# A change to a kernel

A Trainium2 kernel in Tile for eight cores. Each change is traced through the code before it is run; then its result is given, and at the end why.

## The inputs

From the reference program:

~~~python
kernel_name = 'mk_prb_d1_jaxref_r4_a8c214'
_drawn_inputs = setup_float32
def setup_float32(seed: int=0):
    np.random.seed(seed)
    _w = jnp.asarray
    def _L0_attn_setup():
        import jax, jax.numpy as jnp
        import numpy as np
        LAMBDA_0 = 1.0
        EPS = 1e-06
        key = jax.random.key(0)
        ks = jax.random.split(key, 5)
        B, T, D, H = (4, 512, 256, 128)
        x = jax.random.normal(ks[0], (B, T, D), dtype=jnp.float32)
        Wq = jax.random.normal(ks[1], (H, D), dtype=jnp.float32) * D ** (-0.5)
        Wk = jax.random.normal(ks[2], (H, D), dtype=jnp.float32) * D ** (-0.5)
        Wv = jax.random.normal(ks[3], (H, D), dtype=jnp.float32) * D ** (-0.5)
        Wo = jax.random.normal(ks[4], (D, H), dtype=jnp.float32) * H ** (-0.5)
        bq = jnp.zeros((H,), jnp.float32)
        bk = jnp.zeros((H,), jnp.float32)
        bv = jnp.zeros((H,), jnp.float32)
        bo = jnp.zeros((D,), jnp.float32)
        return {'x': x, 'Wq': Wq, 'bq': bq, 'Wk': Wk, 'bk': bk, 'Wv': Wv, 'bv': bv, 'Wo': Wo, 'bo': bo}
    _L0_attn_in = _L0_attn_setup()
    def _L0_ffn_setup():
        import jax, jax.numpy as jnp
        import numpy as np
        IN_DIM = 256
        OUT_DIM = 256
        NUM_EXPERTS = 8
        TOP_K = 2
        key = jax.random.key(0)
        ks = jax.random.split(key, 5)
        s = 1.0 / np.sqrt(IN_DIM)
        x = jax.random.normal(ks[0], (4, 512, IN_DIM), dtype=jnp.float32)
        Wg = jax.random.uniform(ks[1], (IN_DIM, NUM_EXPERTS), jnp.float32, -s, s)
        bg = jnp.zeros((NUM_EXPERTS,), jnp.float32)
        We = jax.random.uniform(ks[2], (NUM_EXPERTS, OUT_DIM, IN_DIM), jnp.float32, -s, s)
        be = jax.random.uniform(ks[3], (NUM_EXPERTS, OUT_DIM), jnp.float32, -s, s)
        return {'x': x, 'Wg': Wg, 'bg': bg, 'We': We, 'be': be}
    _L0_ffn_in = _L0_ffn_setup()
    _d = {'L0_attn_x': _L0_attn_in['x'], 'L0_attn_Wq': _L0_attn_in['Wq'], 'L0_attn_bq': _L0_attn_in['bq'], 'L0_attn_Wk': _L0_attn_in['Wk'], 'L0_attn_bk': _L0_attn_in['bk'], 'L0_attn_Wv': _L0_attn_in['Wv'], 'L0_attn_bv': _L0_attn_in['bv'], 'L0_attn_Wo': _L0_attn_in['Wo'], 'L0_attn_bo': _L0_attn_in['bo'], 'L0_ffn_Wg': _L0_ffn_in['Wg'], 'L0_ffn_bg': _L0_ffn_in['bg'], 'L0_ffn_We': _L0_ffn_in['We'], 'L0_ffn_be': _L0_ffn_in['be']}
    _x0 = _d['L0_attn_x']
    _d['L0_attn_x'] = jax.random.normal(jax.random.fold_in(jax.random.key(0), 1), (4, 2048, 256), dtype=_x0.dtype)
    del _x0
    return _d
def setup_float32(seed=0):
    import zlib
    import numpy as np
    out = dict(_drawn_inputs(seed))
    spreads = {'L0_attn_bq': (0.0, 0.1),
     'L0_attn_bk': (0.0, 0.1),
     'L0_attn_bv': (0.0, 0.1),
     'L0_attn_bo': (0.0, 2.0),
     'L0_ffn_bg': (0.0, 2.0)}
    factors = {'L0_ffn_Wg': 8.0, 'L0_ffn_We': 8.0, 'L0_ffn_be': 191.986}
    for name, (base, spread) in spreads.items():
        noise = np.random.default_rng([zlib.crc32(name.encode()), seed]).standard_normal(out[name].shape)
        drawn = base * np.exp(spread * noise) if base else spread * noise
        out[name] = jnp.asarray(drawn.astype(out[name].dtype))
    for name, factor in factors.items():
        out[name] = (out[name] * factor).astype(out[name].dtype)
    return out
def setup_inputs():
    return {k: jnp.asarray(v).astype(jnp.bfloat16) for k, v in setup_float32(0).items()}
~~~

## The kernel

This version passes the check below.

~~~python
from concourse import mybir, bass
from concourse.libnrt import PhysicalAddress
from concourse.masks import make_identity, make_upper_triangular
from concourse.replica_groups import logical_to_physical_core_id, get_dma_mask_from_physical
import numpy as np
BF = mybir.dt.bfloat16
FH = mybir.dt.float16
F32 = mybir.dt.float32
U32 = mybir.dt.uint32
AL = mybir.AluOpType
AF = mybir.ActivationFunctionType
AX = mybir.AxisListType
E = mybir.EngineType
NT = 8
PIECES = [(0, 2), (2, 4), (4, 6), (6, 7), (7, 8)]
NPIECE = len(PIECES)
NS_STEPS = 5
S_MAX = 64.0
GROUPS = [(0, 2, 9, 7.2), (2, 5, 6, 3.0), (5, 8, 5, 1.9)]
WARM = 8
RES_MAX = 4e-4
TR_TOL = 0.15
ROB_S, ROB_NS = 2048.0, 8
ROB_A, ROB_K = 130.0, 46
T_SEQ = ["s0", "f3", "s1", "p0", "f2", "s2", "p1", "f2", "s0", "f2", "s1", "f2", "s0", "f2", "s1", "f2", "s0", "f2", "s2", "f2",
         "s0", "f2", "s1", "f2", "s0", "f2", "s2", "f2", "s0", "s0", "s1", "s2", "f12", "z0", "z1", "z2", "f2", "g6", "z3", "f2"]
def input_shard_spec():
    return {"L0_attn_x": (("core_a", "core_b"), "hbm", None),
            "L0_ffn_We": (("core_a", "core_b", "hbm"), None, None)}
def cheb_roots(K, a, b):
    k = np.arange(K)
    lam = (a + b) / 2 + (b - a) / 2 * np.cos(np.pi * (2 * k + 1) / (2 * K))
    last = max(lam)
    order, rem = [], [v for v in lam if v != last]
    gx = np.linspace(a, b, 400)
    cur = np.ones(400)
    while rem:
        best = min(rem, key=lambda l: np.max(np.abs(cur * (1 - gx / l))))
        rem.remove(best)
        order.append(best)
        cur = cur * (1 - gx / best)
    return [float(v) for v in order + [last]]
def ns_schedule(b, steps):
    c = 2.0 / (1.0 + b)
    lo = c
    scs = []
    for _ in range(steps):
        lo2 = 1 - (1 - lo) ** 2
        sc = 2.0 / (lo2 + 1.0)
        scs.append(sc)
        lo = lo2 * sc
    return c, scs
def kernel(tc, ins, outs):
    nc = tc.nc
    V, A, G, T = nc.vector, nc.scalar, nc.gpsimd, nc.tensor
    out = outs[0]
    x = ins["L0_attn_x"]
    xv = x[:, :, :].rearrange("b (n p) d -> p (b n) d", p=128)
    outv = out[:, :, :].rearrange("b (h n p) d -> (b h) p n d", h=2, p=128)
    gT_dram = nc.dram_tensor("gT_scratch", [8, NT * 128], FH)
    gams = [cheb_roots(K, 1.0, hi) for _, _, K, hi in GROUPS]
    c_ns, scs = ns_schedule(S_MAX, NS_STEPS)
    X0 = 512.0
    from contextlib import ExitStack
    with ExitStack() as es:
        P = es.enter_context(tc.sbuf_pool(name="sb", bufs=1))
        PN = es.enter_context(tc.psum_pool(name="pn", bufs=4))
        PW = es.enter_context(tc.psum_pool(name="pw", bufs=4))
        def sb(shape, dt, name):
            return P.tile(shape, dt, name=name)
        def pn(name, dt=F32, n=512):
            return PN.tile([128, n], dt, name=name, tag="n")
        def pw(name, dt=F32, n=512):
            return PW.tile([128, n], dt, name=name, tag="w")
        recv = sb([128, 8, NT, 256], BF, "recv")
        srecv = sb([128, 128], FH, "srecv")
        mrecv = sb([128, 256], BF, "mrecv")
        weT = sb([128, 8, 512], BF, "weT")
        osb = sb([128, NT, 256], BF, "osb")
        V.memset(srecv[:], 0.0)
        V.memset(mrecv[:], 0.0)
        cc = es.enter_context(tc.collective(
            replica_groups=[list(range(8))], shared_outs=[recv[:], srecv[:], mrecv[:], weT[:]], sems=3 + 2 * NPIECE))
        x_sb = sb([128, NT, 256], BF, "x_sb")
        wnat = sb([128, 3, 256], BF, "wnat")
        wo = sb([128, 2, 128], BF, "wo")
        brow = sb([128, 2, 128], BF, "brow")
        bv = sb([128, 1], BF, "bv")
        wg = sb([128, 2, 8], BF, "wg")
        bgb = sb([128, 8], BF, "bgb")
        be = sb([8, 256], BF, "be")
        beb = sb([128, 256], FH, "beb")
        bvo = sb([128, 256], FH, "bvo")
        gT = sb([128, NT, 128], FH, "gT")
        bo8 = sb([8, 256], BF, "bo8")
        we = sb([128, 2, 256], BF, "we")
        V.memset(brow[:], 0.0)
        A.preload_act_table_set("natural_log_exp_and_others")
        for i in range(4):
            nc.sync.dma_start(out=x_sb[:, 2 * i:2 * i + 2, :], in_=xv[:, 2 * i:2 * i + 2, :])
            if i == 1:
                nc.sync.dma_start(out=wnat[:, 0, :], in_=ins["L0_attn_Wk"][:, :])
        nc.sync.dma_start(out=brow[0:1, 0, :], in_=ins["L0_attn_bk"][:].unsqueeze(0))
        nc.sync.dma_start(out=wg[:], in_=ins["L0_ffn_Wg"][:, :].rearrange("(a p) e -> p a e", p=128))
        nc.sync.dma_start(out=bgb[:], in_=ins["L0_ffn_bg"][:].unsqueeze(0).to_broadcast([128, 8]))
        nc.sync.dma_start(out=wnat[:, 1, :], in_=ins["L0_attn_Wq"][:, :])
        nc.sync.dma_start(out=wo[:], in_=ins["L0_attn_Wo"][:, :].rearrange("(a p) h -> p a h", p=128))
        nc.sync.dma_start(out=wnat[:, 2, :], in_=ins["L0_attn_Wv"][:, :])
        nc.sync.dma_start(out=we[:], in_=ins["L0_ffn_We"][0, :, :].rearrange("(a p) i -> p a i", p=128))
        nc.sync.dma_start(out=brow[0:1, 1, :], in_=ins["L0_attn_bq"][:].unsqueeze(0))
        nc.sync.dma_start(out=bv[:], in_=ins["L0_attn_bv"][:].unsqueeze(1))
        nc.sync.dma_start(out=be[:], in_=ins["L0_ffn_be"][:, :])
        nc.sync.dma_start(out=bo8[:], in_=ins["L0_attn_bo"][:].unsqueeze(0).to_broadcast([8, 256]))
        warm = sb([128, 512], FH, "warm")
        acc = sb([128, 4], F32, "acc")
        lim = sb([1, 2, 4], F32, "lim")
        G.memset(acc[:], 0.0)
        G.memset(lim[:, 0, :], -1.0)
        G.memset(lim[:, 1, :], RES_MAX)
        G.memset(lim[:, 0, 3:4], 128.0 - TR_TOL)
        G.memset(lim[:, 1, 3:4], 128.0 + TR_TOL)
        ones32 = sb([128, 1], F32, "ones32")
        G.memset(ones32[:], 1.0)
        junk = sb([128, 3, 128], FH, "junk")
        junk2 = sb([128, 128], FH, "junk2")
        oks = sb([1, 2, 4], F32, "oks")
        okf = sb([1, 1], F32, "okf")
        oku = sb([1, 1], U32, "oku")
        ys7 = sb([128, 128], FH, "ys7")
        V.memset(warm[:], 0.0)
        epst = sb([128, 2], F32, "epst")
        V.memset(epst[:, 0:1], 1e-5)
        V.memset(epst[:, 1:2], 1e-19)
        ident = sb([128, 128], FH, "ident")
        make_identity(nc, ident[:])
        identb = sb([128, 128], BF, "identb")
        make_identity(nc, identb[:])
        ones = sb([128, 128], FH, "ones")
        V.memset(ones[:], 1.0)
        V.memset(beb[:], 0.0)
        V.memset(bvo[:], 0.0)
        V.memset(gT[:], 0.0)
        triu = sb([128, 128], FH, "triu")
        make_upper_triangular(nc, triu[:], val=1.0, diag=True)
        iota8 = sb([128, 8], F32, "iota8")
        G.iota(iota8[:], pattern=[[1, 8]], base=0, channel_multiplier=0, allow_small_or_imprecise_dtypes=True)
        im2 = sb([128, 128], FH, "im2")
        ix0 = sb([128, 128], FH, "ix0")
        idg = [sb([128, 128], FH, "idg%d" % gi) for gi in range(3)]
        scaled = [(im2[:], -2.0), (ix0[:], X0)]
        i1g, ig = [], []
        for gi, gam in enumerate(gams):
            i1g.append(sb([128, 128], FH, "i1g%d" % gi))
            ig.append(sb([128, len(gam), 128], FH, "ig%d" % gi))
            scaled.append((i1g[gi][:], 1.0 - gam[0]))
            scaled += [(ig[gi][:, k, :], gam[0] - gam[k]) for k in range(1, len(gam) - 1)]
        scaled += [(idg[gi][:], 1.0 / gam[0]) for gi, gam in enumerate(gams)]
        for i, (t, f) in enumerate(scaled):
            A.mul(t, ident[:], f) if i < 5 else G.tensor_scalar(t, ident[:], f, None, AL.mult)
        def bc(t, n, m=128):
            return t.unsqueeze(1).to_broadcast([128, n, m])
        def fl(t):
            return t.rearrange("p n t -> p (n t)")
        st = sb([128, NT, 6], F32, "st")
        mv = sb([128, NT, 2], F32, "mv")
        rstd = sb([128, NT], F32, "rstd")
        xn = sb([128, NT, 256], FH, "xn")
        xnT = sb([128, 2, NT, 128], FH, "xnT")
        wkT = sb([128, 2, 128], FH, "wkT")
        wqT = sb([128, 2, 128], FH, "wqT")
        wvoT = sb([128, 2, 256], FH, "wvoT")
        woT = sb([128, 256], BF, "woT")
        weM = sb([128, 2, 256], BF, "weM")
        q_ = sb([128, NT, 128], FH, "q_")
        u = sb([128, NT, 128], FH, "u")
        scr = sb([128, 4, 128], BF, "scr")
        ss = sb([128, NT], F32, "ss")
        kn = sb([128, NT], F32, "kn")
        rn = sb([128, NT], F32, "rn")
        vws = sb([128, NT, 256], BF, "vws")
        s_ = sb([128, NT], F32, "s_")
        ssum = sb([128, 128], FH, "ssum")
        b4 = sb([128, 128], FH, "b4")
        lg = sb([128, NT, 8], F32, "lg")
        with tc.manual_schedule(engines={E.PE, E.Activation, E.DVE}):
            pwm = pn("pwm")
            pk = [pn("pk0"), pn("pk1")]
            psum_s = pn("ps_s")
            def dummy(n):
                for _ in range(n):
                    T.matmul(pwm[:], lhsT=warm[:, 0:128], rhs=warm[:], start=True, stop=True)
            def stats(n):
                V.bn_stats(st[:, n, :], x_sb[:, n, :])
            def aggr(n):
                V.bn_aggr(mv[:, n, :], st[:, n, :])
            def rs(n0):
                A.activation(rstd[:, n0:n0 + 2], mv[:, n0:n0 + 2, 1], AF.Ln, bias=epst[:, 0:1], scale=1.0)
                A.activation(rstd[:, n0:n0 + 2], rstd[:, n0:n0 + 2], AF.Exp, scale=-0.5)
            def norm(n):
                V.tensor_scalar(xn[:, n, :], x_sb[:, n, :], mv[:, n, 0:1], rstd[:, n:n + 1], AL.subtract, AL.mult)
            def xtr(n0, eng):
                pt = pw("pt", FH, 1024)
                for i in range(2):
                    for c in range(2):
                        T.transpose(pt[:, (c * 2 + i) * 128:(c * 2 + i + 1) * 128], xn[:, n0 + i, c * 128:(c + 1) * 128], ident[:])
                (A.copy if eng is A else V.tensor_copy)(xnT[:, :, n0:n0 + 2, :], pt[:, 0:512].rearrange("p (c n t) -> p c n t", c=2, n=2))
            def kproj(n0):
                for n in (n0, n0 + 1):
                    for c in range(2):
                        T.matmul(pk[n // 4][:, (n % 4) * 128:(n % 4 + 1) * 128], lhsT=xnT[:, c, n, :], rhs=wkT[:, c, :], start=False, stop=(c == 1 and n % 4 == 3))
            def kbias(g):
                T.matmul(pk[g][:], lhsT=ones[:], rhs=brow[:, 0:1, :].to_broadcast([128, 4, 128]), start=True, stop=False)
            def pks(n):
                return pk[n // 4][:, (n % 4) * 128:(n % 4 + 1) * 128]
            def ksq(n, eng):
                if eng is A:
                    A.activation(scr[:, n % 4, :], pks(n), AF.Square, accum_out=ss[:, n:n + 1])
                else:
                    V.scalar_tensor_tensor(scr[:, n % 4, :], pks(n), 1.0, pks(n), AL.mult, AL.mult, accum_out=ss[:, n:n + 1])
            def knorm(g):
                sl = slice(4 * g, 4 * g + 4)
                A.activation(kn[:, sl], ss[:, sl], AF.Ln, bias=epst[:, 1:2], scale=1.0)
                A.activation(kn[:, sl], kn[:, sl], AF.Exp, scale=0.5)
            def krec(g):
                sl = slice(4 * g, 4 * g + 4)
                V.tensor_scalar(kn[:, sl], kn[:, sl], 1e-6, None, AL.add)
                V.reciprocal(rn[:, sl], kn[:, sl])
            def umul(n, eng):
                if eng is A:
                    A.mul(u[:, n, :], pks(n), rn[:, n:n + 1])
                else:
                    V.tensor_scalar(u[:, n, :], pks(n), rn[:, n:n + 1], None, AL.mult)
            def wetr():
                pt = pw("pte", BF, 1024)
                for c in range(2):
                    for a in range(2):
                        o = (c * 2 + a) * 128
                        T.transpose(pt[:, o:o + 128], we[:, a, c * 128:(c + 1) * 128], identb[:])
                return pt
            def utu(n, dst, first, last):
                T.matmul(dst[:, 0:128], lhsT=u[:, n, :], rhs=u[:, n, :], start=(n == first), stop=(n == last))
            def qproj(g):
                pq = pw("pq")
                T.matmul(pq[:], lhsT=ones[:], rhs=brow[:, 1:2, :].to_broadcast([128, 4, 128]), start=True, stop=False)
                for n in range(4 * g, 4 * g + 4):
                    for c in range(2):
                        T.matmul(pq[:, (n % 4) * 128:(n % 4 + 1) * 128], lhsT=xnT[:, c, n, :], rhs=wqT[:, c, :], start=False, stop=(c == 1 and n == 4 * g + 3))
                return pq
            def qev(g, pq):
                A.copy(fl(q_[:, 4 * g:4 * g + 4]), pq[:])
            def sdot(n):
                V.scalar_tensor_tensor(scr[:, n % 4, :], u[:, n, :], 1.0, q_[:, n, :], AL.mult, AL.mult, accum_out=s_[:, n:n + 1])
            def smul(g):
                sl = slice(4 * g, 4 * g + 4)
                V.tensor_tensor(s_[:, sl], s_[:, sl], kn[:, sl], AL.mult)
            def vproj(i, eng):
                pv = pw("pv")
                T.matmul(pv[:], lhsT=ones[:], rhs=bvo[:].unsqueeze(1).to_broadcast([128, 2, 256]), start=True, stop=False)
                for n in (2 * i, 2 * i + 1):
                    for c in range(2):
                        T.matmul(pv[:, (n % 2) * 256:(n % 2 + 1) * 256], lhsT=xnT[:, c, n, :], rhs=wvoT[:, c, :], start=False, stop=(c == 1 and n % 2 == 1))
                return pv
            def vev(i, pv):
                A.mul(vws[:, 2 * i, :], pv[:, 0:256], s_[:, 2 * i:2 * i + 1])
                V.tensor_scalar(vws[:, 2 * i + 1, :], pv[:, 256:512], s_[:, 2 * i + 1:2 * i + 2], None, AL.mult)
            mx = sb([128, NT, 8], F32, "mx")
            mi = sb([128, NT, 8], U32, "mi")
            mif = sb([128, NT, 2], F32, "mif")
            lg2 = sb([128, NT, 8], F32, "lg2")
            sel = sb([128, NT, 8], F32, "sel")
            sel2 = sb([128, NT, 8], F32, "sel2")
            ex = sb([128, NT, 8], F32, "ex")
            gs = sb([128, NT], F32, "gs")
            gate = sb([128, NT, 8], FH, "gate")
            dummy(WARM)
            stats(0)
            stats(1)
            stats(2)
            aggr(0)
            aggr(1)
            rs(0)
            stats(3)
            stats(4)
            aggr(2)
            aggr(3)
            rs(2)
            ptk = pw("ptk", BF, 1024)
            for c in range(2):
                T.transpose(ptk[:, c * 128:(c + 1) * 128], wnat[:, 0, c * 128:(c + 1) * 128], identb[:])
            norm(0)
            norm(1)
            V.tensor_copy(fl(wkT[:]), ptk[:, 0:256])
            xtr(0, A)
            kbias(0)
            kbias(1)
            stats(5)
            norm(2)
            norm(3)
            aggr(4)
            aggr(5)
            rs(4)
            xtr(2, A)
            kproj(0)
            dummy(2)
            stats(6)
            stats(7)
            aggr(6)
            aggr(7)
            rs(6)
            norm(4)
            norm(5)
            kproj(2)
            ptq = pw("ptq", BF, 1024)
            for c in range(2):
                T.transpose(ptq[:, c * 128:(c + 1) * 128], wnat[:, 1, c * 128:(c + 1) * 128], identb[:])
                T.transpose(ptq[:, (2 + c) * 128:(3 + c) * 128], wo[:, c, :], identb[:])
            norm(6)
            norm(7)
            ksq(0, A)
            ksq(1, A)
            xtr(4, A)
            pe_ = wetr()
            V.tensor_copy(fl(wqT[:]), ptq[:, 0:256])
            V.tensor_copy(woT[:], ptq[:, 256:512])
            ksq(2, A)
            ksq(3, A)
            knorm(0)
            xtr(6, V)
            kproj(4)
            pvo = pw("pvo")
            for c in range(2):
                T.matmul(pvo[:, c * 256:(c + 1) * 256], lhsT=wnat[:, 2, c * 128:(c + 1) * 128], rhs=woT[:], start=True, stop=True)
            kproj(6)
            pb = pn("pb")
            T.matmul(pb[0:1, 0:256], lhsT=bv[:], rhs=woT[:], start=True, stop=True)
            pl = pw("pl")
            for n in range(NT):
                for c in range(2):
                    T.matmul(pl[:, n * 8:(n + 1) * 8], lhsT=xnT[:, c, n, :], rhs=wg[:, c, :], start=(n == 0 and c == 0), stop=(n == NT - 1 and c == 1))
            V.tensor_copy(fl(weM[:]), pe_[:, 0:512])
            krec(0)
            for n in range(4):
                umul(n, V)
            for n in range(4, NT):
                ksq(n, A)
            knorm(1)
            V.tensor_tensor(lg[:], pl[:, 0:64].rearrange("p (n e) -> p n e", e=8), bc(bgb[:], NT, 8), AL.add)
            for n in range(4):
                V.max(mx[:, n, :], lg[:, n, :])
            qproj0 = qproj(0)
            for n in range(4):
                utu(n, psum_s, 0, NT - 1)
            dummy(1)
            krec(1)
            umul(4, V)
            umul(5, V)
            umul(6, A)
            umul(7, A)
            A.copy(fl(wvoT[:]), pvo[:])
            A.copy(bvo[0:1, :], pb[0:1, 0:256])
            qev(0, qproj0)
            qproj1 = qproj(1)
            for n in range(4, NT):
                utu(n, psum_s, 0, NT - 1)
            for n in range(4, NT):
                V.max(mx[:, n, :], lg[:, n, :])
            V.tensor_copy(ssum[:], psum_s[:, 0:128])
            V.tensor_tensor(lg2[:], lg[:], mx[:, :, 0:1].to_broadcast([128, NT, 8]), AL.subtract)
            for n in range(NT):
                V.max_index(mi[:, n, :], mx[:, n, :], lg[:, n, :])
            pu = pn("pu")
            for n in range(4):
                utu(n, pu, 0, 3)
            i8 = iota8[:].unsqueeze(1).to_broadcast([128, NT, 8])
            A.activation(ex[:], lg2[:], AF.Exp)
            A.copy(b4[:], pu[:, 0:128])
            qev(1, qproj1)
            v0 = vproj(0, A)
            v1 = vproj(1, A)
            V.tensor_copy(mif[:], mi[:, :, 0:2])
            for n in range(4):
                sdot(n)
            V.tensor_tensor(sel[:], i8, mif[:, :, 0:1].to_broadcast([128, NT, 8]), AL.is_equal)
            V.tensor_tensor(sel2[:], i8, mif[:, :, 1:2].to_broadcast([128, NT, 8]), AL.is_equal)
            smul(0)
        def half_send(dst, src, sem):
            for arm in tc.SwitchCoreId([E.Pool], n=128):
                pr = arm.logical ^ 1
                d = PhysicalAddress.from_phys(logical_to_physical_core_id(pr, arm.node_id_4), node_id=arm.node_id_4)
                if arm.logical % 2 == 0:
                    mask = get_dma_mask_from_physical(arm.pa.phys, d.phys)
                    cc.remote_dma(dst, src, remote_sem=sem, pid=d.pnc, routing_id=d.rid, dma_engine_mask=mask)
                else:
                    mask = get_dma_mask_from_physical(d.phys, arm.pa.phys)
                    cc.wait_inc(sem, bin(mask).count("1"), acquire=[dst])
        cc.remote_dma_broadcast_einops(weT[:], weM[:].rearrange("p c o -> p (c o)"), remote_sem=cc.sems[2 + 2 * NPIECE], repeat="R p f -> S p R f")
        cc.wait_inc(cc.sems[2 + 2 * NPIECE], 16, acquire=[weT[:]])
        half_send(srecv[:], ssum[:], cc.sems[0])
        uT = sb([128, NT, 128], FH, "uT")
        qT = sb([128, NT, 128], FH, "qT")
        YT = sb([128, NT, 128], FH, "YT")
        YQY = sb([128, NT, 2, 128], FH, "YQY")
        Am = sb([128, NT, 128], FH, "Am")
        XT = sb([128, NT, 128], FH, "XT")
        scT = sb([128, NT, 128], FH, "scT")
        Z = sb([128, NT, 128], FH, "Z")
        sbase = sb([128, 2, 128], FH, "sbase")
        msum = sb([128, 256], BF, "msum")
        mpf = sb([128, NT, 256], F32, "mpf")
        mpre = sb([128, NT, 256], BF, "mpre")
        gB = sb([128, 8, NT * 128], FH, "gB")
        xgs, pfs = {}, {}
        PB = {n: n0 for n0, n1 in PIECES for n in range(n0, n1)}
        def tr8(src):
            pt = pw("ptu", FH, 1024)
            for n in range(NT):
                T.transpose(pt[:, n * 128:(n + 1) * 128], src[:, n, :], ident[:])
            return pt
        def gating(n, eng):
            xgs[n] = P.tile([128, 2, 8, 128], FH, name="xg", tag="xg", bufs=8)
            for c in range(2):
                eng.tensor_tensor(xgs[n][:, c], xnT[:, c, n, :].unsqueeze(1).to_broadcast([128, 8, 128]), gB[:, :, n * 128:(n + 1) * 128], AL.mult)
        def pfo(n):
            return pfs[PB[n]][:, (n - PB[n]) * 256:(n - PB[n] + 1) * 256]
        def ffn_steps(n):
            if PB[n] == n:
                pfs[n] = pw("pf")
            T.matmul(pfo(n), lhsT=gT[:, n, :], rhs=beb[:], start=(PB[n] == n), stop=False)
            yield
            for c in range(2):
                for e in range(8):
                    T.matmul(pfo(n), lhsT=xgs[n][:, c, e, :], rhs=weT[:, e, c * 256:(c + 1) * 256], start=False, stop=False)
                    yield
            done.append(n)
        done = []
        def all_ffn(tiles):
            for n in tiles:
                yield from ffn_steps(n)
        def fill(it, m):
            for _ in range(m):
                if next(it, 1) is not None:
                    return
        def local_out(n):
            T.matmul(pfo(n), lhsT=scT[:, n, :], rhs=vws[:, n, :], start=False, stop=False)
            T.matmul(pfo(n), lhsT=qT[:, n, :], rhs=mpre[:, n, :] if n else mrecv[:], start=False, stop=(PB.get(n + 1) != PB[n]))
        def zpair(i):
            pz = pn("pz")
            for j in range(2):
                n = 2 * i + j
                T.matmul(pz[:, j * 256:(j + 1) * 256], lhsT=XT[:, n, :], rhs=YQY[:, n, :, :].rearrange("p a t -> p (a t)"), start=(j == 0), stop=(j == 1))
            return pz
        def zev(i, pz):
            pzv = pz[:].rearrange("p (n a t) -> p n a t", n=2, a=2)
            A.copy(Z[:, 2 * i:2 * i + 2, :], pzv[:, :, 1, :])
            V.tensor_tensor(scT[:, 2 * i:2 * i + 2, :], pzv[:, :, 0, :], bc(triu[:], 2), AL.mult)
        def robust():
            c0, sc = ns_schedule(ROB_S, ROB_NS)
            gam = cheb_roots(ROB_K, 1.0, ROB_A)
            def t32(name, bufs=1, n=4):
                return P.tile([128, n, 128], F32, name=name, tag=name, bufs=bufs)
            id32 = t32("id32", n=1)
            V.tensor_copy(id32[:, 0, :], ident[:])
            for g in range(2):
                n0 = 4 * g
                ps = pn("rS")
                T.matmul(ps[:], lhsT=ident[:], rhs=bc(sbase[:, g, :], 4), start=True, stop=False)
                for c in range(3):
                    T.matmul(ps[:, (c + 1) * 128:512], lhsT=u[:, n0 + c, :], rhs=bc(u[:, n0 + c, :], 3 - c), start=False, stop=(c == 2))
                Y = t32("rY", 2)
                V.tensor_scalar(fl(Y[:]), ps[:], c0, None, AL.mult)
                X = t32("rX", 2)
                V.scalar_tensor_tensor(X[:], Y[:], -0.5, bc(id32[:, 0, :], 4), AL.mult, AL.add)
                V.tensor_scalar(fl(X[:]), fl(X[:]), 2.0 * c0 * sc[0], None, AL.mult)
                for k in range(ROB_NS):
                    if k:
                        px = pn("rpx")
                        for j in range(4):
                            T.matmul(px[:, j * 128:(j + 1) * 128], lhsT=Y[:, j, :], rhs=X[:, j, :], start=(j == 0), stop=(j == 3))
                        X2 = t32("rX", 2)
                        V.scalar_tensor_tensor(fl(X2[:]), px[:], -0.5, fl(X[:]), AL.mult, AL.add)
                        V.tensor_scalar(fl(X2[:]), fl(X2[:]), 2.0 * sc[k], None, AL.mult)
                        X = X2
                    if k < ROB_NS - 1:
                        py = pn("rpy")
                        for j in range(4):
                            T.matmul(py[:, j * 128:(j + 1) * 128], lhsT=Y[:, j, :], rhs=Y[:, j, :], start=(j == 0), stop=(j == 3))
                        Y2 = t32("rY", 2)
                        V.scalar_tensor_tensor(fl(Y2[:]), py[:], -0.5, fl(Y[:]), AL.mult, AL.add)
                        V.tensor_scalar(fl(Y2[:]), fl(Y2[:]), 2.0 * sc[k], None, AL.mult)
                        Y = Y2
                uT32 = t32("ruT")
                V.tensor_copy(fl(uT32[:]), fl(uT[:, n0:n0 + 4, :]))
                YT32 = t32("rYT")
                p = pn("rp")
                for j in range(4):
                    T.matmul(p[:, j * 128:(j + 1) * 128], lhsT=X[:, j, :], rhs=uT32[:, j, :], start=(j == 0), stop=(j == 3))
                V.tensor_copy(fl(YT32[:]), p[:])
                A.copy(fl(YT[:, n0:n0 + 4, :]), fl(YT32[:]))
                p = pn("rp")
                for j in range(4):
                    T.matmul(p[:, j * 128:(j + 1) * 128], lhsT=uT32[:, j, :], rhs=X[:, j, :], start=(j == 0), stop=(j == 3))
                A.copy(YQY[:, n0:n0 + 4, 1, :], p[:].rearrange("p (n t) -> p n t", n=4))
                p = pn("rp")
                for j in range(4):
                    T.matmul(p[:, j * 128:(j + 1) * 128], lhsT=YT[:, n0 + j, :], rhs=qT[:, n0 + j, :], start=(j == 0), stop=(j == 3))
                A.copy(YQY[:, n0:n0 + 4, 0, :], p[:].rearrange("p (n t) -> p n t", n=4))
                A32 = t32("rA")
                p = pn("rp")
                for j in range(4):
                    T.matmul(p[:, j * 128:(j + 1) * 128], lhsT=uT32[:, j, :], rhs=YT32[:, j, :], start=(j == 0), stop=(j == 3))
                V.tensor_tensor(A32[:], p[:].rearrange("p (n t) -> p n t", n=4), bc(id32[:, 0, :], 4), AL.add)
                R = t32("rR", 2)
                V.tensor_scalar(R[:], bc(id32[:, 0, :], 4), 1.0 / gam[0], None, AL.mult)
                X32 = t32("rXT")
                V.tensor_copy(fl(X32[:]), fl(R[:]))
                for k in range(1, ROB_K):
                    p = pn("rp")
                    for j in range(4):
                        T.matmul(p[:, j * 128:(j + 1) * 128], lhsT=A32[:, j, :], rhs=R[:, j, :], start=(j == 0), stop=(j == 3))
                    R2 = t32("rR", 2)
                    V.scalar_tensor_tensor(fl(R2[:]), fl(R[:]), gam[k - 1], p[:], AL.mult, AL.subtract)
                    V.scalar_tensor_tensor(R2[:], R2[:], 1.0 / gam[k], bc(triu[:], 4), AL.mult, AL.mult)
                    R = R2
                    V.tensor_tensor(fl(X32[:]), fl(X32[:]), fl(R[:]), AL.add)
                V.tensor_copy(fl(XT[:, n0:n0 + 4, :]), fl(X32[:]))
                for i in (2 * g, 2 * g + 1):
                    zev(i, zpair(i))
            pm = pn("rpm")
            for n in range(NT):
                T.matmul(pm[:, 0:256], lhsT=Z[:, n, :], rhs=vws[:, n, :], start=(n == 0), stop=(n == NT - 1))
            A.copy(msum[:], pm[:, 0:256])
        with tc.manual_schedule(engines={E.PE, E.Activation, E.DVE}):
            V.tensor_tensor(sbase[:, 0, :], srecv[:], ident[:], AL.add)
            V.tensor_tensor(sbase[:, 1, :], sbase[:, 0, :], b4[:], AL.add)
            V.tensor_tensor(sel[:], sel[:], sel2[:], AL.add)
            v2 = vproj(2, A)
            Xs, Ys, pss = [], [], []
            for g in range(2):
                ps = pn("psS")
                T.matmul(ps[:], lhsT=ident[:], rhs=bc(sbase[:, g, :], 4), start=True, stop=False)
                for c in range(3):
                    T.matmul(ps[:, (c + 1) * 128:512], lhsT=u[:, 4 * g + c, :], rhs=bc(u[:, 4 * g + c, :], 3 - c), start=False, stop=(c == 2))
                pss.append(ps)
            V.tensor_tensor(ex[:], ex[:], sel[:], AL.mult)
            V.tensor_reduce(gs[:], ex[:], AX.X, AL.add)
            V.reciprocal(gs[:], gs[:])
            V.tensor_tensor(gate[:], ex[:], gs[:].unsqueeze(2).to_broadcast([128, NT, 8]), AL.mult)
            pgt = pn("pgt", FH, 1024)
            for n in range(NT):
                T.transpose(pgt[0:8, n * 128:(n + 1) * 128], gate[:, n, :], ident[:])
            vev(0, v0)
            for g in range(2):
                Y = P.tile([128, 4, 128], FH, name="Y%d" % g, tag="Y%d" % g, bufs=2)
                A.activation(fl(Y[:]), pss[g][:], AF.Copy, scale=c_ns)
                Ys.append(Y)
            A.copy(ys7[:], Ys[1][:, 3, :])
            V.tensor_copy(fl(gT[0:8]), pgt[0:8, :])
            for g in range(2):
                X = P.tile([128, 4, 128], FH, name="X%d" % g, tag="X%d" % g, bufs=2)
                V.scalar_tensor_tensor(X[:], Ys[g][:], -0.5 * X0, bc(ix0[:], 4), AL.mult, AL.add)
                Xs.append(X)
            ptu = tr8(u)
            pscale = c_ns / X0
            for k in range(NS_STEPS):
                for g in range(2):
                    X, Y = Xs[g], Ys[g]
                    if k < NS_STEPS - 1:
                        py = pn("py")
                        T.matmul(py[:], lhsT=im2[:], rhs=fl(Y[:]), start=True, stop=False)
                        for j in range(4):
                            T.matmul(py[:, j * 128:(j + 1) * 128], lhsT=Y[:, j, :], rhs=Y[:, j, :], start=False, stop=(j == 3))
                        Y2 = P.tile([128, 4, 128], FH, name="Y%d" % g, tag="Y%d" % g, bufs=2)
                        A.activation(fl(Y2[:]), py[:], AF.Copy, scale=-scs[k])
                        Ys[g] = Y2
                    if k > 0:
                        px = pn("px")
                        for j in range(4):
                            T.matmul(px[:, j * 128:(j + 1) * 128], lhsT=Y[:, j, :], rhs=X[:, j, :], start=(j == 0), stop=(j == 3))
                        X2 = P.tile([128, 4, 128], FH, name="X%d" % g, tag="X%d" % g, bufs=2)
                        V.scalar_tensor_tensor(fl(X2[:]), px[:], -0.5, fl(X[:]), AL.mult, AL.add)
                        Xs[g] = X2
                if k == 0:
                    vev(1, v1)
                    for n in range(4, NT):
                        sdot(n)
                    smul(1)
                    nc.sync.dma_start(out=gT_dram[:, :], in_=fl(gT[0:8]))
                    for i in range(4):
                        nc.sync.dma_start(out=gB[:, :, i * 256:(i + 1) * 256],
                                          in_=gT_dram[:, i * 256:(i + 1) * 256].unsqueeze(0).to_broadcast([128, 8, 256]))
                    V.tensor_tensor(beb[0:8, :], be[:], bo8[:], AL.add)
                    for n in (0, 2, 3, 4, 5):
                        gating(n, G)
                if k == 1:
                    A.copy(fl(uT[:]), ptu[:])
                    vev(2, v2)
                    v3 = vproj(3, A)
                if k == 2:
                    vev(3, v3)
                    ptq2 = tr8(q_)
                if k == 3:
                    A.copy(fl(qT[:]), ptq2[:])
                pscale *= 2.0 * scs[k]
            V.scalar_tensor_tensor(junk2[:], Xs[1][:, 3, :], pscale / c_ns, ys7[:], AL.mult, AL.mult, accum_out=acc[:, 3:4])
            gating(1, V)
            ff = all_ffn(range(NT))
            Rs = {}
            fill(ff, 4)
            for g in range(2):
                X = Xs[g]
                py = pn("pyt")
                for j in range(4):
                    T.matmul(py[:, j * 128:(j + 1) * 128], lhsT=X[:, j, :], rhs=uT[:, 4 * g + j, :], start=(j == 0), stop=(j == 3))
                A.activation(fl(YT[:, 4 * g:4 * g + 4, :]), py[:], AF.Copy, scale=pscale)
                fill(ff, 3)
            for gi, (c0, c1, K, hi) in enumerate(GROUPS):
                m = c1 - c0
                gam = gams[gi]
                pa = pn("pa")
                T.matmul(pa[:, 0:m * 128], lhsT=ident[:], rhs=bc(i1g[gi][:], m), start=True, stop=False)
                for j in range(m):
                    T.matmul(pa[:, j * 128:(j + 1) * 128], lhsT=uT[:, c0 + j, :], rhs=YT[:, c0 + j, :], start=False, stop=(j == m - 1))
                R = P.tile([128, m, 128], FH, name="R%d" % gi, tag="R%d" % gi, bufs=5)
                V.scalar_tensor_tensor(R[:], pa[:, 0:m * 128].rearrange("p (n t) -> p n t", n=m), -1.0 / (gam[0] * gam[1]), bc(triu[:], m), AL.mult, AL.mult)
                Rs[gi] = R
                A.copy(fl(Am[:, c0:c1, :]), pa[:, 0:m * 128])
            yq = []
            for g in range(2):
                p1 = pw("p1")
                for j in range(4):
                    T.matmul(p1[:, j * 128:(j + 1) * 128], lhsT=uT[:, 4 * g + j, :], rhs=Xs[g][:, j, :], start=(j == 0), stop=(j == 3))
                yq.append(lambda g=g, p1=p1: A.activation(YQY[:, 4 * g:4 * g + 4, 1, :], p1[:].rearrange("p (n t) -> p n t", n=4), AF.Copy, scale=pscale))
            def p2mm(g):
                p2 = pn("p2")
                for j in range(4):
                    n = 4 * g + j
                    T.matmul(p2[:, j * 128:(j + 1) * 128], lhsT=YT[:, n, :], rhs=qT[:, n, :], start=(j == 0), stop=(j == 3))
                yq.append(lambda: A.copy(YQY[:, 4 * g:4 * g + 4, 0, :], p2[:].rearrange("p (n t) -> p n t", n=4)))
            kk = [1, 1, 1]
            def step(gi):
                c0, c1, K, hi = GROUPS[gi]
                m = c1 - c0
                gam = gams[gi]
                R = Rs[gi]
                k = kk[gi]
                kk[gi] += 1
                if k < K - 1:
                    pr = pn("pr")
                    T.matmul(pr[:, 0:m * 128], lhsT=ig[gi][:, k, :], rhs=fl(R[:]), start=True, stop=False)
                    for j in range(m):
                        T.matmul(pr[:, j * 128:(j + 1) * 128], lhsT=Am[:, c0 + j, :], rhs=R[:, j, :], start=False, stop=(j == m - 1))
                    R2 = P.tile([128, m, 128], FH, name="R%d" % gi, tag="R%d" % gi, bufs=5)
                    V.scalar_tensor_tensor(R2[:], pr[:, 0:m * 128].rearrange("p (n t) -> p n t", n=m), -1.0 / gam[k + 1], bc(triu[:], m), AL.mult, AL.mult)
                    Rs[gi] = R2
                    if k == K - 2:
                        A.activation(junk[:, 0:m, :], R2[:], AF.Square, accum_out=acc[:, gi:gi + 1])
                V.tensor_tensor(XT[:, c0:c1, :], bc(idg[gi][:], m) if k == 1 else XT[:, c0:c1, :], R[:], AL.add)
            for yv in yq[:2]:
                yv()
            for ev in T_SEQ:
                op, i = ev[0], int(ev[1:])
                if op == "s":
                    step(i)
                elif op == "f":
                    fill(ff, i)
                elif op == "p":
                    p2mm(i)
                    yq[2 + i]()
                elif op == "g":
                    gating(i, V)
                else:
                    zev(i, zpair(i))
            pm = pn("pm")
            for n in range(NT):
                T.matmul(pm[:, 0:256], lhsT=Z[:, n, :], rhs=vws[:, n, :], start=(n == 0), stop=(n == NT - 1))
            A.copy(msum[:], pm[:, 0:256])
            pc = pn("pc")
            T.matmul(pc[0:1, 0:4], lhsT=ones32[:], rhs=acc[:], start=True, stop=True)
            V.tensor_tensor(oks[:, 0, :], pc[0:1, 0:4], lim[:, 0, :], AL.is_ge)
            V.tensor_tensor(oks[:, 1, :], pc[0:1, 0:4], lim[:, 1, :], AL.is_le)
            V.tensor_reduce(okf[:], oks[:].rearrange("p a b -> p (a b)"), AX.X, AL.min)
            V.tensor_copy(oku[:], okf[:])
        ok = nc.values_load(oku[0:1, 0:1], engines=[E.PE, E.Activation, E.DVE], min_val=0, max_val=1,
                            skip_runtime_bounds_check_because="the value is a minimum of comparison results")
        with tc.If(ok == 0):
            robust()
        half_send(mrecv[:], msum[:], cc.sems[1])
        def sources(par):
            return [r for r in range(1, 8) if r % 2 == par]
        def total(par):
            n = 0
            for r in sources(par):
                n += bin(get_dma_mask_from_physical(logical_to_physical_core_id(r, 0), logical_to_physical_core_id(0, 0))).count("1")
            return n
        def collect(p, par):
            n0, n1 = PIECES[p]
            cc.wait_inc(cc.sems[2 + 2 * p + par], total(par), acquire=[recv[:, r, n0:n1] for r in sources(par)])
            f = 2 - par
            for n in range(n0, n1):
                nc.sync.dma_start(out=outv[f:8:2][:, :, n].rearrange("r p d -> p r d"), in_=recv[:, f:8:2, n])
        order = [[(p, 0), (p, 1)] for p in range(NPIECE)]
        with tc.manual_schedule(engines={E.PE, E.Activation, E.DVE}):
            pmms = []
            for i in range(4):
                pmm = pn("pmm")
                for n in (2 * i, 2 * i + 1):
                    if n < NT - 1:
                        T.matmul(pmm[:, (n % 2) * 256:(n % 2 + 1) * 256], lhsT=Z[:, n, :], rhs=vws[:, n, :], start=True, stop=True)
                pmms.append(pmm)
            def prefix(n):
                d = pmms[(n - 1) // 2][:, ((n - 1) % 2) * 256:((n - 1) % 2 + 1) * 256]
                V.tensor_tensor(mpf[:, n, :], d, mrecv[:] if n == 1 else mpf[:, n - 1, :], AL.add)
                A.copy(mpre[:, n, :], mpf[:, n, :])
            prefix(1)
            prefix(2)
            prefix(3)
            for p, (n0, n1) in enumerate(PIECES):
                while n1 - 1 not in done:
                    fill(ff, 1)
                if p == 0:
                    fill(ff, 12)
                for n in range(n0, n1):
                    local_out(n)
                pb_ = pfs[PB[n0]]
                V.tensor_tensor(fl(osb[:, n0:n1]), pb_[:, 0:256 * (n1 - n0)], fl(x_sb[:, n0:n1]), AL.add)
                if p == 0:
                    for n in (4, 5, 6, 7):
                        prefix(n)
                    gating(7, V)
                for arm in tc.SwitchCoreId([E.Pool, E.SP], n=128):
                    rank = arm.logical % 8
                    if rank:
                        d = PhysicalAddress.from_phys(logical_to_physical_core_id(arm.logical - rank, arm.node_id_4), node_id=arm.node_id_4)
                        mask = get_dma_mask_from_physical(arm.pa.phys, d.phys)
                        cc.remote_dma(recv[:, rank, n0:n1], osb[:, n0:n1], remote_sem=cc.sems[2 + 2 * p + rank % 2], pid=d.pnc, routing_id=d.rid, dma_engine_mask=mask)
                    else:
                        for pp, par in order[p]:
                            collect(pp, par)
                nc.gpsimd.dma_start(out=outv[0][:, n0:n1], in_=osb[:, n0:n1])
~~~

## The check

Each version is built for the chip and then run in the instruction-level simulator with its race detector on. The run must end, and the outputs must be finite and agree with the reference within bounds. A version can fail by a data race, a semaphore race, a deadlock, NaN or inf, wrong values, a read of memory that it has not written, or a refusal by the build. The simulator fills memory that was never written with NaN and refuses most reads of bytes that still belong to an earlier tile. Tile gives a tile its slot at its first write; tiles of one tag take their slots in the order in which the code first writes them, while other ready work may be reordered; a deadlock over slots is found when the kernel is built.

## Change 1, to the kernel above

~~~diff
--- before.py
+++ after.py
@@ -20,8 +20,8 @@
 WARM = 8
 RES_MAX = 4e-4
 TR_TOL = 0.15
-ROB_S, ROB_NS = 2048.0, 8
-ROB_A, ROB_K = 130.0, 46
+ROB_S, ROB_NS = 2048.0, 15
+ROB_A, ROB_K = 130.0, 64
 T_SEQ = ["s0", "f3", "s1", "p0", "f2", "s2", "p1", "f2", "s0", "f2", "s1", "f2", "s0", "f2", "s1", "f2", "s0", "f2", "s2", "f2",
          "s0", "f2", "s1", "f2", "s0", "f2", "s2", "f2", "s0", "s0", "s1", "s2", "f12", "z0", "z1", "z2", "f2", "g6", "z3", "f2"]
 def input_shard_spec():
@@ -417,7 +417,7 @@
                 T.transpose(pt[:, n * 128:(n + 1) * 128], src[:, n, :], ident[:])
             return pt
         def gating(n, eng):
-            xgs[n] = P.tile([128, 2, 8, 128], FH, name="xg", tag="xg", bufs=8)
+            xgs[n] = P.tile([128, 2, 8, 128], FH, name="xg", tag="xg", bufs=5)
             for c in range(2):
                 eng.tensor_tensor(xgs[n][:, c], xnT[:, c, n, :].unsqueeze(1).to_broadcast([128, 8, 128]), gB[:, :, n * 128:(n + 1) * 128], AL.mult)
         def pfo(n):
@@ -454,77 +454,64 @@
             A.copy(Z[:, 2 * i:2 * i + 2, :], pzv[:, :, 1, :])
             V.tensor_tensor(scT[:, 2 * i:2 * i + 2, :], pzv[:, :, 0, :], bc(triu[:], 2), AL.mult)
         def robust():
-            c0, sc = ns_schedule(ROB_S, ROB_NS)
-            gam = cheb_roots(ROB_K, 1.0, ROB_A)
-            def t32(name, bufs=1, n=4):
-                return P.tile([128, n, 128], F32, name=name, tag=name, bufs=bufs)
-            id32 = t32("id32", n=1)
-            V.tensor_copy(id32[:, 0, :], ident[:])
-            for g in range(2):
-                n0 = 4 * g
+            c0 = 2.0 / (1.0 + ROB_S)
+            al = 4.0 / (ROB_A ** 0.5 + 1.0) ** 2
+            bt = ((ROB_A ** 0.5 - 1.0) / (ROB_A ** 0.5 + 1.0)) ** 2
+            H = range(2)
+            def t32(name, n=4):
+                return [P.tile([128, n, 128], F32, name="%s%d" % (name, g)) for g in H]
+            def quad(name, lhs, rhs):
+                p = pn(name)
+                for j in range(4):
+                    T.matmul(p[:, j * 128:(j + 1) * 128], lhsT=lhs[:, j, :], rhs=rhs[:, j, :], start=(j == 0), stop=(j == 3))
+                return p
+            def v4(p):
+                return p[:].rearrange("p (n t) -> p n t", n=4)
+            id32 = P.tile([128, 128], F32, name="id32")
+            V.tensor_copy(id32[:], ident[:])
+            spare = [mpf[:, 2 * i:2 * i + 2, :].rearrange("p a (b t) -> p (a b) t", b=2) for i in range(4)]
+            Y, X, B = spare[0:2], t32("rX"), spare[2:4]
+            for g in H:
                 ps = pn("rS")
                 T.matmul(ps[:], lhsT=ident[:], rhs=bc(sbase[:, g, :], 4), start=True, stop=False)
                 for c in range(3):
-                    T.matmul(ps[:, (c + 1) * 128:512], lhsT=u[:, n0 + c, :], rhs=bc(u[:, n0 + c, :], 3 - c), start=False, stop=(c == 2))
-                Y = t32("rY", 2)
-                V.tensor_scalar(fl(Y[:]), ps[:], c0, None, AL.mult)
-                X = t32("rX", 2)
-                V.scalar_tensor_tensor(X[:], Y[:], -0.5, bc(id32[:, 0, :], 4), AL.mult, AL.add)
-                V.tensor_scalar(fl(X[:]), fl(X[:]), 2.0 * c0 * sc[0], None, AL.mult)
-                for k in range(ROB_NS):
-                    if k:
-                        px = pn("rpx")
-                        for j in range(4):
-                            T.matmul(px[:, j * 128:(j + 1) * 128], lhsT=Y[:, j, :], rhs=X[:, j, :], start=(j == 0), stop=(j == 3))
-                        X2 = t32("rX", 2)
-                        V.scalar_tensor_tensor(fl(X2[:]), px[:], -0.5, fl(X[:]), AL.mult, AL.add)
-                        V.tensor_scalar(fl(X2[:]), fl(X2[:]), 2.0 * sc[k], None, AL.mult)
-                        X = X2
-                    if k < ROB_NS - 1:
-                        py = pn("rpy")
-                        for j in range(4):
-                            T.matmul(py[:, j * 128:(j + 1) * 128], lhsT=Y[:, j, :], rhs=Y[:, j, :], start=(j == 0), stop=(j == 3))
-                        Y2 = t32("rY", 2)
-                        V.scalar_tensor_tensor(fl(Y2[:]), py[:], -0.5, fl(Y[:]), AL.mult, AL.add)
-                        V.tensor_scalar(fl(Y2[:]), fl(Y2[:]), 2.0 * sc[k], None, AL.mult)
-                        Y = Y2
-                uT32 = t32("ruT")
-                V.tensor_copy(fl(uT32[:]), fl(uT[:, n0:n0 + 4, :]))
-                YT32 = t32("rYT")
-                p = pn("rp")
-                for j in range(4):
-                    T.matmul(p[:, j * 128:(j + 1) * 128], lhsT=X[:, j, :], rhs=uT32[:, j, :], start=(j == 0), stop=(j == 3))
-                V.tensor_copy(fl(YT32[:]), p[:])
-                A.copy(fl(YT[:, n0:n0 + 4, :]), fl(YT32[:]))
-                p = pn("rp")
-                for j in range(4):
-                    T.matmul(p[:, j * 128:(j + 1) * 128], lhsT=uT32[:, j, :], rhs=X[:, j, :], start=(j == 0), stop=(j == 3))
-                A.copy(YQY[:, n0:n0 + 4, 1, :], p[:].rearrange("p (n t) -> p n t", n=4))
-                p = pn("rp")
-                for j in range(4):
-                    T.matmul(p[:, j * 128:(j + 1) * 128], lhsT=YT[:, n0 + j, :], rhs=qT[:, n0 + j, :], start=(j == 0), stop=(j == 3))
-                A.copy(YQY[:, n0:n0 + 4, 0, :], p[:].rearrange("p (n t) -> p n t", n=4))
-                A32 = t32("rA")
-                p = pn("rp")
-                for j in range(4):
-                    T.matmul(p[:, j * 128:(j + 1) * 128], lhsT=uT32[:, j, :], rhs=YT32[:, j, :], start=(j == 0), stop=(j == 3))
-                V.tensor_tensor(A32[:], p[:].rearrange("p (n t) -> p n t", n=4), bc(id32[:, 0, :], 4), AL.add)
-                R = t32("rR", 2)
-                V.tensor_scalar(R[:], bc(id32[:, 0, :], 4), 1.0 / gam[0], None, AL.mult)
-                X32 = t32("rXT")
-                V.tensor_copy(fl(X32[:]), fl(R[:]))
-                for k in range(1, ROB_K):
-                    p = pn("rp")
-                    for j in range(4):
-                        T.matmul(p[:, j * 128:(j + 1) * 128], lhsT=A32[:, j, :], rhs=R[:, j, :], start=(j == 0), stop=(j == 3))
-                    R2 = t32("rR", 2)
-                    V.scalar_tensor_tensor(fl(R2[:]), fl(R[:]), gam[k - 1], p[:], AL.mult, AL.subtract)
-                    V.scalar_tensor_tensor(R2[:], R2[:], 1.0 / gam[k], bc(triu[:], 4), AL.mult, AL.mult)
-                    R = R2
-                    V.tensor_tensor(fl(X32[:]), fl(X32[:]), fl(R[:]), AL.add)
-                V.tensor_copy(fl(XT[:, n0:n0 + 4, :]), fl(X32[:]))
-                for i in (2 * g, 2 * g + 1):
-                    zev(i, zpair(i))
+                    T.matmul(ps[:, (c + 1) * 128:512], lhsT=u[:, 4 * g + c, :], rhs=bc(u[:, 4 * g + c, :], 3 - c), start=False, stop=(c == 2))
+                V.tensor_scalar(fl(Y[g][:]), ps[:], c0, None, AL.mult)
+                V.tensor_scalar(X[g][:], bc(id32[:], 4), c0, None, AL.mult)
+            with tc.For_i(0, ROB_NS, 1):
+                for g in H:
+                    px = quad("rpx", Y[g], X[g])
+                    py = quad("rpy", Y[g], Y[g])
+                    V.scalar_tensor_tensor(fl(X[g][:]), fl(X[g][:]), 2.0, px[:], AL.mult, AL.subtract)
+                    V.scalar_tensor_tensor(fl(Y[g][:]), fl(Y[g][:]), 2.0, py[:], AL.mult, AL.subtract)
+            D, R, Q = t32("rD"), t32("rR"), Y
+            for g in H:
+                n0 = 4 * g
+                V.tensor_copy(fl(R[g][:]), fl(uT[:, n0:n0 + 4, :]))
+                p = quad("rp", X[g], R[g])
+                V.tensor_copy(fl(D[g][:]), p[:])
+                A.copy(fl(YT[:, n0:n0 + 4, :]), fl(D[g][:]))
+                p = quad("rp", R[g], X[g])
+                A.copy(YQY[:, n0:n0 + 4, 1, :], v4(p))
+                p = quad("rp", YT[:, n0:n0 + 4], qT[:, n0:n0 + 4])
+                A.copy(YQY[:, n0:n0 + 4, 0, :], v4(p))
+                p = quad("rp", R[g], D[g])
+                V.tensor_tensor(B[g][:], v4(p), bc(id32[:], 4), AL.add)
+                V.memset(X[g][:], 0.0)
+                V.memset(D[g][:], 0.0)
+                V.tensor_copy(R[g][:], bc(id32[:], 4))
+            with tc.For_i(0, ROB_K, 1):
+                for g in H:
+                    V.tensor_scalar(Q[g][:], R[g][:], al, None, AL.mult)
+                    V.scalar_tensor_tensor(D[g][:], D[g][:], bt, Q[g][:], AL.mult, AL.add)
+                    V.tensor_tensor(X[g][:], X[g][:], D[g][:], AL.add)
+                    p = quad("rp", B[g], D[g])
+                    V.tensor_tensor(Q[g][:], v4(p), bc(triu[:], 4), AL.mult)
+                    V.tensor_tensor(R[g][:], R[g][:], Q[g][:], AL.subtract)
+            for g in H:
+                V.tensor_copy(fl(XT[:, 4 * g:4 * g + 4, :]), fl(X[g][:]))
+            for i in range(4):
+                zev(i, zpair(i))
             pm = pn("rpm")
             for n in range(NT):
                 T.matmul(pm[:, 0:256], lhsT=Z[:, n, :], rhs=vws[:, n, :], start=(n == 0), stop=(n == NT - 1))
@@ -680,7 +667,7 @@
             V.tensor_tensor(oks[:, 1, :], pc[0:1, 0:4], lim[:, 1, :], AL.is_le)
             V.tensor_reduce(okf[:], oks[:].rearrange("p a b -> p (a b)"), AX.X, AL.min)
             V.tensor_copy(oku[:], okf[:])
-        ok = nc.values_load(oku[0:1, 0:1], engines=[E.PE, E.Activation, E.DVE], min_val=0, max_val=1,
+        ok = nc.values_load(oku[0:1, 0:1], min_val=0, max_val=1,
                             skip_runtime_bounds_check_because="the value is a minimum of comparison results")
         with tc.If(ok == 0):
             robust()
~~~

### Trace

1. The diff, hunk by hunk.
 - Constants: `ROB_NS` goes from 8 to 15 and `ROB_K` from 46 to 64. Only `robust()` uses them.
 - `gating`: tag "xg" in pool P goes from `bufs=8` to `bufs=5`. Each tile is [128, 2, 8, 128] FH, 4096 bytes per partition.
 - `robust()` is rewritten. It has new tiles id32, rX0/1, rD0/1, rR0/1, reuses `mpf` through `spare`, draws PSUM from `pn` (tag "n"), and holds two `tc.For_i` loops inside `tc.If`.
 - `values_load` loses `engines=[...]`.

2. Constants. `c0 = 2/(1+2048)`, `al` and `bt` are Python floats, used as immediates. No list is indexed by the loop counter, so a rolled loop with 15 or 64 trips needs no per-trip constant. `cheb_roots` and `ns_schedule` are still used at the top of `kernel`. Nothing dangles here.

3. The "xg" tag: who writes it, in which order? Inside the second `manual_schedule` block, at `k == 0`: `for n in (0, 2, 3, 4, 5): gating(n, G)`. That is five first writes, on Pool. After the Newton loop comes `gating(1, V)`, the sixth. `"g6"` in `T_SEQ` gives the seventh, on V. `gating(7, V)` in the piece loop gives the eighth. With eight slots none of them had to wait. With five, tiles 0, 2, 3, 4, 5 fill every slot, and tile 1 needs one of those five to be released before its first write on V.

4. What releases a slot? A release depends on all accessors of the tile. The readers are the matmuls in `ffn_steps`: `lhsT=xgs[n][:, c, e, :]`, 2 × 8 = 16 per tile, after one `gT`/`beb` matmul. Each is followed by a `yield`, so a tile takes 17 steps. `all_ffn(range(NT))` starts with n = 0, so the first slot to come free is that of tile 0, after 17 steps of `ff`.

5. How many steps of `ff` does PE reach on its own? `fill(ff, 4)` follows `gating(1, V)` in the code: the beb matmul and three reads of xg 0. In the `pyt` loop, `fill(ff, 3)` runs for g = 0 and g = 1, giving 10 steps in all: one beb matmul and nine reads of xg 0 (c = 0, e = 0..7, and c = 1, e = 0). Seven reads remain. Those ten need gT, beb, weT, Xs, uT and xg 0, all written before `gating(1, V)` or by another engine, so PE can run them while V waits.

6. What lies on PE between step 10 and step 17 of `ff`? Next are the three `pa` groups, with operands `i1g`, `uT` and `YT`; YT is evacuated by A from `pyt`. None needs V to go past `gating(1, V)`. On tag "n" with 4 slots, pyt, pyt, pa, pa, pa makes five tiles, and the fifth takes the slot of a `pyt` that A has read. Then come the two `p1` groups, in tag "w", whose pending readers are in `yq`, run on A by `for yv in yq[:2]`. After that `T_SEQ` begins with `"s0"`, and only then `"f3"`.

7. Does `"s0"` need V? `step(0)`: k = 1, K = 9, so k < 8 and PE issues `T.matmul(pr[:, 0:m * 128], lhsT=ig[gi][:, k, :], rhs=fl(R[:]), ...)` with R = `Rs[0]`. That tile is written by `V.scalar_tensor_tensor(R[:], pa[:, 0:m * 128]...)` in the `GROUPS` loop, which stands after `gating(1, V)` on V.

8. Could V issue that R ahead of `gating(1, V)`? Both stand under `tc.manual_schedule(engines={E.PE, E.Activation, E.DVE})`, which names DVE and PE; their order there is the written order, and the Trainium skill describes VectorE's queue as strict FIFO. PE has the same constraint: it starts matmuls in program order and only weight loads are pulled ahead. So `step(0)`'s matmul cannot be passed by the seven remaining reads of xg 0.

9. The cycle therefore stands:
 - `gating(1, V)` on V waits for the slot of xg 0;
 - that slot waits for the 16th read of xg 0 on PE;
 - that read is behind the `pr` matmul of the first `"s0"` on PE;
 - that matmul waits for R of group 0 from V;
 - R of group 0 is behind `gating(1, V)` on V.

 Could another slot come free earlier? Tiles 2 to 5 are read only after tile 0 and tile 1 in `ff`, later still. Could Pool's order help, with tile 1 taking a slot before tile 5? First writes of a tag go in code order, so tile 1 is sixth. The finding is a circular wait on a slot, independent of data and timing.

10. Had the sixth write been satisfied, would the later ones matter? `g6` comes near the end of `T_SEQ`. Up to there the fills add well over 40 steps, so tiles 0 and 1 would be released; it is no second cycle. It does not alter step 9.

11. `spare`: `mpf[:, 2*i:2*i+2, :]` is 2 × 256 F32, viewed as 4 × 128; four views cover n = 0..7 without overlap. Y and B are written whole before use, and `prefix` writes `mpf[:, n]` again after the `If`, reading n − 1 only for n ≥ 2, already written. No stale read follows.

12. The first loop: `px = quad("rpx", Y[g], X[g])` reads the old Y and X, `py` reads the old Y, then X and Y are updated in place by V from one PSUM operand and one SBUF operand. X ← 2X − YX and Y ← 2Y − YY is Newton's iteration. Two PSUM tiles per g and two g take four "n" slots. This closes.

13. The second loop: Q = Y is dead by then as Y and is written by `V.tensor_scalar(Q[g][:], ...)` before it is read. X and D are memset after their last matmul reads, in data order that Tile tracks; R is copied from id32. fp32 meets fp32 in each `quad`, FH meets FH in the one on YT and qT. Space shrinks: old robust tiles were 20.5 KiB, new ones 12.5 KiB, and xg falls by 12 KiB. No refusal over space.

14. `values_load` now feeds every engine, which suits loops inside the `If` that synchronise all engines. The printed lines show nothing against it.

15. Weighing: the rewritten `robust()` holds up in the trace, while the "xg" tag gives a cycle between V and PE that no schedule escapes. A slot deadlock is found at build, before any simulation. The forecast is a deadlock, with the only doubt being whether the manual order is as strict as its name and the queues imply.

Verdict before the run: it deadlocks (chance of passing: 5 in 100).

### Result

The version deadlocked.

~~~text
concourse.bass_interp.DeadlockException: Deadlock detected!
Tile xg_851 (needed by I-852, InstTensorTensor from kernel.py::422) is waiting for a slot of tag 'xg' (without tag= or offset=, a tile's tag is its name) of pool 'sb' (bufs=5); all of that tag's slots are held by xg_710, xg_713, xg_716, xg_719, xg_722.
If the tiles on a line above must be live at the same time, raise bufs= for their tag or give some of them another tag.
Core 0, ins I-853, InstTensorTensor from kernel.py::422 deadlocked waiting for instruction I-852, InstTensorTensor from kernel.py::422 to start in instruction I-853
Core 0, ins I-882, InstTensorScalarPtr from kernel.py::611 deadlocked waiting for instruction I-853, InstTensorTensor from kernel.py::422 to start in instruction I-882
Core 0, ins I-883, InstTensorCopy from kernel.py::613 deadlocked waiting for instruction I-882, InstTensorScalarPtr from kernel.py::611 to complete in instruction I-883
Core 0, ins I-890, InstTensorScalarPtr from kernel.py::611 deadlocked waiting for instruction I-882, InstTensorScalarPtr from kernel.py::611 to start in instruction I-890
Core 0, ins I-891, InstTensorCopy from kernel.py::613 deadlocked waiting for instruction I-890, InstTensorScalarPtr from kernel.py::611 to complete in instruction I-891
Core 0, ins I-891, InstTensorCopy from kernel.py::613 deadlocked waiting for instruction I-883, InstTensorCopy from kernel.py::613 to start in instruction I-891
Core 0, ins I-898, InstTensorScalarPtr from kernel.py::611 deadlocked waiting for instruction I-890, InstTensorScalarPtr from kernel.py::611 to start in instruction I-898
Core 0, ins I-899, InstTensorCopy from kernel.py::613 deadlocked waiting for instruction I-891, InstTensorCopy from kernel.py::613 to start in instruction I-899
Core 0, ins I-910, InstActivation from kernels/kernel.
~~~

## Why change 1 failed

Another version passed the same check. Against the failing version:

~~~diff
--- before.py
+++ after.py
@@ -417,7 +417,7 @@
                 T.transpose(pt[:, n * 128:(n + 1) * 128], src[:, n, :], ident[:])
             return pt
         def gating(n, eng):
-            xgs[n] = P.tile([128, 2, 8, 128], FH, name="xg", tag="xg", bufs=5)
+            xgs[n] = P.tile([128, 2, 8, 128], FH, name="xg", tag="xg", bufs=6)
             for c in range(2):
                 eng.tensor_tensor(xgs[n][:, c], xnT[:, c, n, :].unsqueeze(1).to_broadcast([128, 8, 128]), gB[:, :, n * 128:(n + 1) * 128], AL.mult)
         def pfo(n):
~~~

The message names the wait: tile `xg_851`, needed by I-852, finds all five slots of tag `xg` held. At `k == 0` the code writes `for n in (0, 2, 3, 4, 5): gating(n, G)`, which fills `bufs=5`. `gating(1, V)` is the sixth first write, so it needs the slot of an earlier tile.

The first slot to come free is that of tile 0, after its 16 matmul reads. Before the first `"s0"` in `T_SEQ`, PE issues 4 + 3 + 3 = 10 steps of `ff`: the `beb` matmul and nine reads, leaving seven. PE then reaches `step(0)`, whose `pr` matmul reads `Rs[0]`. That R is written on DVE after `gating(1, V)`; the message shows it as I-882 waiting for I-853 to start. The seven remaining reads stand behind `pr`, so the circle closes. Which PE instruction closes it is likely this `pr` matmul, because the printed message is cut off.

The rule comes from the code and the message: under `manual_schedule` PE and DVE keep the written order, and a slot is freed only after all its tile's reads. The same lines stand in the original kernel, where `bufs=8` covered all eight tiles.

`bufs=6` gives tile 1 its own slot. Tiles 6 and 7 then need tiles 0 and 1 released, whose reads come earlier on PE, so this cures the cycle.

On a chip. The build stops while the instructions are being ordered, so no program exists and nothing reaches a chip.

The trace in hindsight. The forecast was right, by the right cause. Step 9 decided it; steps 3 to 8 supply the counts, and the recount agrees: eight tiles, 17 steps per tile, ten steps issued, seven reads left.

One step has a false number. Step 10 says the fills before `g6` add "well over 40 steps"; they add 3 + 16 + 8 + 12 + 2 = 41. With the earlier ten that is 51, which is three tiles of 17, so its conclusion holds.

The doubt in step 15 about the strictness of the manual order is settled for DVE by I-882 waiting for I-853 to start; the printed part of the message holds no PE line, so for PE it rests on the code. The rewritten `robust()` and the `values_load` without `engines=` remain in the version that passed, so step 14's opinion stands as far as the check reaches.

To carry over. When a change lowers `bufs` of a tag under a manual schedule, list that tag's first writes in code order and, for each one beyond the count, check that all reads of the tile it replaces can be issued without anything placed after that write on its own engine.
